# A change to a kernel

A Trainium2 kernel in raw Bass. Each change is traced through the code before it is run; then its result is given, and at the end why.

## The inputs

From the reference program:

~~~python
kernel_name = 'mk_audio_tower_d1_tok_audfeat512_r4_853c15'
~~~

The reference program's inputs, by name, type and shape:

~~~text
x: float32 [8, 64, 1000]
L0_tok_W1: float32 [202, 808]
L0_tok_b1: float32 [808]
L0_tok_W2: float32 [808, 128]
L0_tok_b2: float32 [128]
L0_attn_A: float32 [32, 32]
L0_attn_B: float32 [32, 128]
L0_attn_C: float32 [128, 32]
L0_attn_D: float32 [128]
L0_attn_log_dt: float32 [128]
L0_attn_W_out: float32 [128, 128]
L0_attn_b_out: float32 [128]
L0_ffn_Wuz: float32 [256, 128]
L0_ffn_buz: float32 [256]
L0_ffn_Wwz: float32 [256, 256]
L0_ffn_bwz: float32 [256]
L0_ffn_Wur: float32 [256, 128]
L0_ffn_bur: float32 [256]
L0_ffn_Wwr: float32 [256, 256]
L0_ffn_bwr: float32 [256]
L0_ffn_Wu: float32 [256, 128]
L0_ffn_bu: float32 [256]
L0_ffn_Ww: float32 [256, 256]
L0_ffn_bw: float32 [256]
L0_ffn_Wo: float32 [128, 256]
L0_ffn_bo: float32 [128]
~~~

## The kernel

This version passes the check below. Parts that the changes do not touch are left out, as marked.

~~~python
from contextlib import ExitStack
import concourse.bass as bass
from concourse import mybir
ALU = mybir.AluOpType
ACT = mybir.ActivationFunctionType
F32 = mybir.dt.float32
BF16 = mybir.dt.bfloat16
F16 = mybir.dt.float16
U32 = mybir.dt.uint32
AX = mybir.AxisListType.X
HALF_PI = 1.5707963267948966
# ... lines 12 to 29 stand in the diff
    KP = dft.shape[0]
    PATCH = 2 * KP
    NS = LEN // PATCH
    NF = PATCH // 2 + 1
    T = NC * NS
    NT = T * NB
    HID = W1.shape[1]
    DM = W2.shape[1]
    N = A.shape[0]
    H = Wwz.shape[0]
    KH = H // 128
    CH = 16
    CT = CH * NB
    NCH = T // CH
    MC = -(-HID // 128)
    ML = HID - 128 * (MC - 1)
    NP = 4
    CP = NC // NP
    PT = CP * NS * NB
    HT = PT // 2
    QS = (-(-PT // CT) + 1) // 2, (PT // CT) // 2
    NG = 2 * NP
# ... lines 52 to 54 left out
    with ExitStack() as ctx:
        def sb(name, shape, dt=F32):
            return ctx.enter_context(nc.sbuf_tensor(name, shape, dt))
        def sem(name):
            return ctx.enter_context(nc.semaphore(name))
        x_sb = sb("x_sb", [128, NP, LEN])
        dft_sb = sb("dft_sb", [KP, 2, 2, NF])
        ident = sb("ident", [128, 128])
        ident_bf = sb("ident_bf", [128, 128], BF16)
        patT = sb("patT", [KP, 2, PT])
        magT = sb("magT", [NF, NT])
        angT = sb("angT", [NF, NT])
        absre = sb("absre", [NF, PT])
        imag = sb("imag", [NF, NP, PT])
        absim = sb("absim", [NF, NP, PT])
        neghalf = sb("neghalf", [NF, NP, PT])
        re2 = sb("re2", [NF, PT])
        im2 = sb("im2", [NF, PT])
        power = sb("power", [NF, PT])
        denom = sb("denom", [NF, PT])
        rdenom = sb("rdenom", [NF, PT])
# ... lines 76 to 78 left out
        bias_rows = sb("bias_rows", [32, 128])
        spare = sb("spare", [1, 3])
        biasT = sb("biasT", [128, 32])
        bsum = sb("bsum", [128, 3 * KH])
        gbias = sb("gbias", [128, 3 * KH])
# ... lines 84 to 99 left out
        Wout_sb = sb("Wout_sb", [128, DM])
        WoutT = sb("WoutT", [128, DM])
# ... lines 102 to 105 left out
        A_sb = sb("A_sb", [N, N])
        AT = sb("AT", [N, N])
        B_sb = sb("B_sb", [N, DM])
        dtrow = sb("dtrow", [1, DM])
        dtsum = sb("dtsum", [1, 1])
        dtcol = sb("dtcol", [128, 1])
# ... lines 112 to 117 left out
        eye = sb("eye", [128, N])
        eye2 = sb("eye2", [128, N])
        XY = sb("XY", [128, 2, N])
        Dn = sb("Dn", [128, N])
        AbarT = sb("AbarT", [128, N])
        BbarT = sb("BbarT", [DM, N])
# ... lines 124 to 131 left out
        WuT = sb("WuT", [128, 3 * KH, 128])
# ... lines 133 to 138 left out
        x2 = sb("x2", [128, DM])
        x2T = sb("x2T", [128, CT])
        gin = sb("gin", [128, CH, 3, KH * NB])
# ... lines 142 to 160 left out
        ps = ctx.enter_context(nc.psum_tensor("ps", [128, 8, 512], F32))
        def bank(i, p=128, w=512):
            return ps[0:p, i, 0:w]
# ... lines 164 to 173 left out
        ps_p = bank(2, 128, CT)
        ps_x = [bank(1, 128, CT), ps_p]
        ps_o = bank(7, 128, DM)
        x_in = [sem(f"x_in{g}") for g in range(NP)]
# ... lines 178 to 183 stand in the diff
        pool_passed = sem("pool_passed")
# ... lines 185 to 191 left out
        rden_done = sem("rden_done")
        fold_done = sem("fold_done")
        re_read = sem("re_read")
        im_read = sem("im_read")
        re2_im2 = sem("re2_im2")
        absim_done = sem("absim_done")
        power_done = sem("power_done")
        mag_done = sem("mag_done")
        den_done = sem("den_done")
        tang_done = sem("tang_done")
# ... lines 202 to 204 left out
        su_act = sem("su_act")
        su_dve = sem("su_dve")
        su_pool = sem("su_pool")
        su_pe = sem("su_pe")
        sq_psum = sem("sq_psum")
        b_psum = sem("b_psum")
        c_w_psum = sem("c_w_psum")
        wct_done = sem("wct_done")
        wT_done = sem("wT_done")
# ... lines 214 to 217 left out
        out_read = sem("out_read")
# ... lines 219 to 224 left out
        xT_copied = sem("xT_copied")
        h1b_done = sem("h1b_done")
        y0_psum = sem("y0_psum")
        y0_read = sem("y0_read")
# ... lines 229 to 231 left out
        xy_done = sem("xy_done")
        bar_done = sem("bar_done")
# ... lines 234 to 242 left out
        x2_done = sem("x2_done")
        x2T_psum = sem("x2T_psum")
        x2T_done = sem("x2T_done")
        gx_psum = sem("gx_psum")
        gin_done = sem("gin_done")
        gp_chain = sem("gp_chain")
# ... lines 249 to 267 left out
        res_done = sem("res_done")
# ... lines 269 to 275 stand in the diff
            return s0, s1, slice(128 * s0, 128 * s1)
        def group(n):
            return PT * (n // 2) + (n % 2) * GM, QS[n % 2]
        def msize(m):
            return 128 if m < MC - 1 else ML
        def gate_cols(m):
            return slice(m * NB, (m + 1) * NB)
        HALVES = 2 * NEWTON
        SLOTS, taken = {}, EARLY
        for n in range(NG):
            for m in range(MC):
                for slot in range(2):
                    if taken < HALVES and not (n in (2, 4) and slot == 1 and m in (XT_PIECE, SKIP_PIECE)):
# ... lines 289 to 304 stand in the diff
            return v.tensor_tensor_scan(out=dst, data0=coef[:].rearrange("p s i -> p (s i)"),
                                        data1=addend[:].rearrange("p s i -> p (s i)"), initial=0.0,
                                        op0=ALU.mult, op1=ALU.add)
# ... lines 308 to 331 left out
        def _(pool):
# ... lines 333 to 351 left out
            pool.dma_start(bias_rows[0:MC - 1, :],
                           b1[0:128 * (MC - 1)].rearrange("(m p) -> m p", p=128)).then_inc(rows_in, 16)
            pool.dma_start(bias_rows[MC - 1:MC, 0:ML],
                           b1[128 * (MC - 1):HID].rearrange("(m p) -> m p", m=1)).then_inc(rows_in, 16)
            for i, v in enumerate((bur, buz, bu, bwr, bwz, bw)):
                r = MC + KH * i
                pool.dma_start(bias_rows[r:r + KH, :],
# ... lines 359 to 373 stand in the diff
                pool.wait_ge(wT_done, g + 1)
                pool.tensor_scalar(part[0], src, W_CLAMP, -W_CLAMP, ALU.min, ALU.max).then_inc(wp_done, 1)
                pool.wait_ge(wp_done, 4 * g + 1)
                pool.tensor_tensor(wres[:], src, part[0], ALU.subtract).then_inc(wp_done, 1)
                pool.wait_ge(wp_done, 4 * g + 2)
                pool.tensor_copy(part[1], wres[:]).then_inc(wp_done, 1)
                pool.wait_ge(wp_done, 4 * g + 3)
                pool.tensor_tensor(part[2], wres[:], part[1], ALU.subtract).then_inc(wp_done, 1)
                pool.wait_ge(wp_done, 4 * g + 4)
            def tok_head(n):
                nq = group(n)[1]
                if n:
                    pool.wait_ge(y0_read, n)
                pool.wait_ge(out_read, n + 1)
                for q in range(nq):
                    last = pool.tensor_tensor(h1b[:, q, :], h1[:, q, :], bout_bc[:], ALU.add)
                last.then_inc(h1b_done, 1)
                pool.wait_ge(mv_done, n + 1)
# ... lines 392 to 412 stand in the diff
                src = gin[:, s0:s0 + CH // 2, g, :]
                part = [gparts[:, i, s0:s0 + CH // 2, g, :] for i in range(3)]
                pool.wait_ge(gin_done, 6 * c + 2 * g + 2)
                pool.sem_inc(pool_passed, 1)
                pool.tensor_copy(part[0], src).then_inc(gp_chain, 1)
                pool.wait_ge(gp_chain, base + 1)
# ... lines 419 to 424 left out
            def post(c):
                pool.wait_ge(mv2_done, c + 1)
                pool.sem_inc(pool_passed, 1)
                pool.tensor_scalar(vare2[:], mv2[:, 1:2], EPS, None, ALU.add).then_inc(ve2_done, 1)
                pool.wait_ge(ve2_done, c + 1)
                pool.tensor_tensor(rstd2[:], vare2[:], expo_ln[:, 0:1], ALU.pow).then_inc(rstd2_done, 1)
                pool.tensor_copy(hres[:, bass.ds(c * DM, DM)], h2[:]).then_inc(h2_stored, 1)
# ... lines 432 to 448 left out
            def body(c, first, last, first_store=False):
# ... lines 450 to 461 left out
                if not last:
# ... lines 463 to 472 stand in the diff
                body(c, False, False)
            body(NCH - 1, False, True)
            copy_states(NCH - 1, 1)
            result(NCH - 1, False)
# ... lines 477 to 492 stand in the diff
                if g and h == 0:
                    act.wait_ge(spec_psum, 2 * g)
                a.activation(patT[:, 0, cols], ps_patT(0, g, h)[:, 0:cols.stop - cols.start],
                             ACT.Copy).then_inc(patT0_copied, 1)
            def abs_re(g, h):
                act.wait_ge(spec_psum, 2 * g + h + 1)
                if g and h == 0:
                    act.wait_ge(ang_done, g)
# ... lines 501 to 519 stand in the diff
                a.activation(spare[:, i:i + 1], ones_row[:, 0:1], f)
            def newton(i):
                ps_nt, ps_nx = newton_bank(i)
                if i % 2 == 0:
                    act.wait_ge(nt_psum, i // 2 + 1)
                    a.activation(Dn[0:N, :], ps_nt, ACT.Copy).then_inc(dn_done, 1)
                else:
                    act.wait_ge(nx_psum, i // 2 + 1)
# ... lines 528 to 533 stand in the diff
            load_table(0, ACT.Sqrt)
# ... lines 535 to 538 left out
                abs_im(0, h)
# ... lines 540 to 558 stand in the diff
                a.activation(states[0:N, k * NB:(k + 1) * NB], ps_s[k // (CH // 2)][:, k1 * NB:(k1 + 1) * NB],
                             ACT.Tanh).then_inc(s_done, 1)
            def copy_weights(i):
                act.wait_ge(su_pe, 4 + i)
# ... lines 563 to 568 left out
                else:
# ... lines 570 to 572 left out
                    a.activation(WoT[:].rearrange("p a d -> p (a d)"), ps[:, b, 256:512], ACT.Copy,
                                 scale=1.0 / H_SCALE).then_inc(wT_done, 1)
            def copy_xT(n):
# ... lines 576 to 581 stand in the diff
                if (n, m, slot) in SCANS:
                    k = SCANS[n, m, slot]
                    ssm_tanh(k // CH, k % CH)
            for n in range(NG):
                nt = group(n)[1] * CT
                g = n // 2 + 1
                for m in range(MC):
# ... lines 589 to 592 left out
                    a.activation(hid[0:k, p % 2, 0:nt], ps_hid[p % 2][0:k, 0:nt], ACT.Gelu,
                                 bias=biasT[0:k, m:m + 1]).then_inc(gelu_done, 1)
# ... lines 595 to 611 left out
                    if n % 2 == 1 and g < NP and m == 2:
                        arctangent(g)
                    if n % 2 == 1 and g + 1 < NP and m in (4, 6):
# ... lines 615 to 642 stand in the diff
                    t = CH * c + j
# ... lines 644 to 647 left out
                    if scan_2 and j < CH - 1:
                        ssm_tanh(c + 2, j + 1)
                    if scan_3 and j == CH - 1:
# ... lines 651 to 656 stand in the diff
                        copy_gin(c + 1, j - GATES_AT - 1, False)
                    if out_before and j == LOGIT_AT + 1:
# ... lines 659 to 667 left out
            a.activation(tanh_o[:], logit[:], ACT.Tanh, scale=0.5).then_inc(tanho_done, 1)
# ... lines 669 to 679 stand in the diff
                if g and h == 0:
                    dve.wait_ge(spec_psum, 2 * g)
                v.tensor_scalar(patT[:, 1, cols], ps_patT(1, g, h)[:, 0:cols.stop - cols.start], 0.0, None,
                                ALU.add).then_inc(patT1_copied, 1)
            def read_spectra(g, h):
                cols = slice(h * HT, (h + 1) * HT)
                dve.wait_ge(spec_psum, 2 * g + h + 1)
                v.tensor_scalar(imag[:, g, cols], ps_im(g, h), 0.0, None, ALU.add).then_inc(im_read, 1)
                dve.wait_ge(absre_done, 2 * g + h + 1)
# ... lines 689 to 705 stand in the diff
                                ALU.bitwise_and).then_inc(sign_done, 1)
            def angle(g):
                dve.wait_ge(sign_done, g + 1)
# ... lines 709 to 720 stand in the diff
            dve.wait_ge(bf_ident, 3)
            dve.wait_ge(consts, 14)
            for i, src in enumerate((AT, A_sb)):
                v.scalar_tensor_tensor(out=Mt[:, i, :], in0=src[:], scalar=negdt[0:N, :], in1=eye[0:N, :],
                                       op0=ALU.mult, op1=ALU.add).then_inc(su_dve, 1)
# ... lines 726 to 741 left out
            dve.wait_ge(su_act, 4)
            v.tensor_tensor(bsum[:], biasT[:, MC:MC + 3 * KH], biasT[:, MC + 3 * KH:MC + 6 * KH],
                            ALU.add).then_inc(su_dve, 1)
            dve.wait_ge(su_dve, 12)
            v.tensor_scalar(gbias[:], bsum[:], G_SCALE, None, ALU.mult).then_inc(su_dve, 1)
# ... lines 747 to 762 stand in the diff
                if n:
                    dve.wait_ge(h1b_done, n)
# ... lines 765 to 770 stand in the diff
                last.then_inc(st_done, 1)
                dve.wait_ge(st_done, n + 1)
                for q in range(nq):
                    last = v.bn_aggr(mv[:, q, :], stats[:, q, :])
                last.then_inc(mv_done, 1)
            def norm(n):
                dve.wait_ge(rstd_done, n + 1)
                for q in range(group(n)[1]):
# ... lines 779 to 815 stand in the diff
                    dve.wait_ge(h2_stored, c)
                v.tensor_tensor(h2[:], ps_p, hres[:, bass.ds(c * DM, DM)], ALU.add).then_inc(h2_done, 1)
            def post_stats(c):
                dve.wait_ge(h2_done, c + 1)
                v.bn_stats(stats2[:], h2[:]).then_inc(st2_done, 1)
            def post_aggr(c):
                dve.wait_ge(st2_done, c + 1)
                dve.sem_inc(dve_passed, 1)
                v.bn_aggr(mv2[:], stats2[:]).then_inc(mv2_done, 1)
            def post_norm(c):
# ... lines 826 to 838 stand in the diff
                    h_prev = hseq[:, (j - 1) % CH, :, 1]
                    dve.wait_ge(r_done, t + 1)
                    v.scalar_tensor_tensor(out=rh_hi[:], in0=tanh_r[:], scalar=1.0, in1=h_prev,
                                           op0=ALU.add, op1=ALU.mult).then_inc(rh_hi_done, 1)
# ... lines 843 to 856 left out
                    if not first and j == CH // 2:
                        dve.wait_ge(hchunk_done, 2 * c)
                    scan(v, hseq[:, j].rearrange("p s i -> p (s i)")).then_inc(h_full, 1)
# ... lines 860 to 865 stand in the diff
                        post_stats(c + 1)
# ... lines 867 to 880 left out
        def _(pe):
            mm, tr = nc.tensor.matmul, nc.tensor.transpose
            def transposes(g, h):
                s0, s1, cols = patches(h)
                if h == 0:
                    pe.wait_ge(x_in[g], 16)
                if 2 * g + h > 1:
                    pe.wait_ge(patT0_copied, 2 * g + h)
                    pe.wait_ge(patT1_copied, 2 * g + h)
                for k in range(2):
                    for sg in range(s0, s1):
                        n0 = sg * PATCH + k * KP
                        last = tr(ps_patT(k, g, h)[:, (sg - s0) * 128:(sg - s0 + 1) * 128],
                                  x_sb[:, g, n0:n0 + KP], ident[:])
                last.then_inc(patT_psum, 1)
# ... lines 896 to 926 left out
            pe.wait_ge(su_dve, 2)
            pe.wait_ge(consts, 14)
            mm(bank(3)[:, 0:1], ones_row[:], dtsum[:], start=True, stop=True).then_inc(su_pe, 1)
            spectra(0, 0)
# ... lines 931 to 949 stand in the diff
            def ssm_step(c, k, first=False):
                if not first:
                    pe.wait_ge(s_done, CH * c + k)
                k0, k1 = (k - 1) % CH, k % (CH // 2)
                mm(ps_s[k // (CH // 2)][:, k1 * NB:(k1 + 1) * NB], AbarT[:], states[:, k0 * NB:(k0 + 1) * NB],
                   start=False, stop=(k1 == CH // 2 - 1), skip_group_check=True).then_inc(s_psum, 1)
            def ssm_out(c, first):
                pe.wait_ge(s_done, CH * (c + 1))
# ... lines 958 to 971 stand in the diff
                            last = tr(bank(b)[:, k * H + m * 128:k * H + (m + 1) * 128],
                                      wnat[:, i, m, k * 128:(k + 1) * 128], ident[:])
# ... lines 974 to 982 left out
                last.then_inc(su_pe, 1)
            def serial(n, m, slot):
                if (n, m, slot) in SLOTS:
# ... lines 986 to 1001 stand in the diff
                    ssm_step(k // CH, k % CH, k == 0)
            def up(n, m, half):
                t0, nq = group(n)
# ... lines 1005 to 1011 left out
            def down(n, m):
                nq = group(n)[1]
# ... lines 1014 to 1022 left out
                if m == MC - 1:
# ... lines 1024 to 1029 stand in the diff
            def skip(n):
                t0, nq = group(n)
                pe.wait_ge(xT_copied, n + 1)
                for q in range(nq):
                    last = mm(ps_row[:, q * DM:(q + 1) * DM], xlnT[:, t0 + q * CT:t0 + (q + 1) * CT], WDT[:],
                              start=(q == 0), stop=(q == nq - 1), skip_group_check=True)
                last.then_inc(y0_psum, 1)
            pe.wait_ge(su_dve, 15)
            for n in range(NG):
                g = n // 2 + 1
                shared = n % 2 == 0 and n < NG - 2 and n > 0
                if n % 2 == 0:
# ... lines 1042 to 1052 stand in the diff
                        if m == 0 and n:
                            wait_newton(SLOTS[n, 0, 0] - 1)
                        spectra(g, m // 2)
                    if n and m == XT_PIECE:
                        if shared:
                            wait_newton(SLOTS[n, m, 0])
                        transpose_x(n - 1)
                    if n and m == SKIP_PIECE:
# ... lines 1061 to 1066 stand in the diff
                        transpose_weights(WEIGHTS_AT[(n, m + 1) if m < MC - 1 else (n + 1, 0)])
                    if m:
                        down(n, m - 1)
# ... lines 1070 to 1091 stand in the diff
                for i in range(3):
                    mm(ps_gate[g], ident_bf[:], gparts[:, i, j, g, :], start=(i == 0), stop=False,
# ... lines 1094 to 1107 left out
            def output_product(c, k):
                if k == 0:
                    pe.wait_ge(hchunk_done, 2 * c + 2)
                last = mm(ps_o, hchunk[:, k].rearrange("p t b -> p (t b)"), WoT[:, k, :],
# ... lines 1112 to 1133 stand in the diff
                for j in range(CH):
# ... lines 1135 to 1138 left out
                    recur_hi(0, h_hi[:, :, 1])
# ... lines 1140 to 1146 stand in the diff
                    recur_lo(1, h_lo[:]).then_inc(z_psum, 1)
# ... lines 1148 to 1155 left out
                    if post_next or j < CH - 1:
# ... lines 1157 to 1159 left out
                        place_inputs(*nxt, 0)
# ... lines 1161 to 1166 stand in the diff
                        transpose_x2(c + 1)
# ... lines 1168 to 1194 left out
    both = np.stack([cos, sin], axis=1).reshape(2, _PATCH // 2, 2, _PATCH // 2 + 1)
# ... lines 1196 to 1214 left out
~~~

## The check

Each version is built for the chip and then run in the instruction-level simulator with its race detector on. The run must end, and the outputs must be finite and agree with the reference within bounds. A version can fail by a data race, a semaphore race, a deadlock, NaN or inf, wrong values, a read of memory that it has not written, or a refusal by the build. The simulator fills memory that was never written with NaN and refuses most reads of bytes that still belong to an earlier tile.

## Change 1, to the kernel above

~~~diff
--- before.py
+++ after.py
@@ -12,18 +12,19 @@
 TINY = 1e-30
 TINY_POWER = 1e-34
 EPS = 1e-5
-NEWTON = 50
-EARLY = 16
-XT_PIECE, SKIP_PIECE = 3, 5
-SCAN_PIECE = 3
-SCAN_AHEAD = 6
-WEIGHTS_AT = {(5, 2): 0, (5, 3): 1, (5, 5): 2, (6, 1): 3, (6, 2): 4}
-WEIGHT_BANKS = (0, 1, 3, 0, 1)
+NEWTON = 42
+EARLY = 14
+XT_PIECE, SKIP_PIECE = 4, 6
+SCAN_FROM = 5, 3
+WEIGHTS_AT = {(5, 3): 0, (5, 4): 1, (5, 5): 2, (5, 6): 3, (6, 0): 4}
+WEIGHT_BANKS = (1, 2, 1, 2, 1)
+FIRST_GATES = {2: (0, 1), 4: (2, 3), 6: (4, 5)}
 W_SCALE = 2.0 ** 8
 H_SCALE = 2.0 ** 14
 G_SCALE = W_SCALE * H_SCALE
 W_CLAMP = 60000.0
 OUT_AT, NORM_AT, TRANSPOSE_AT, LOGIT_AT, GATES_AT = 2, 4, 5, 6, 7
+LAST_ROWS_AT = 2
 def audio_tower(nc, x, W1, b1, W2, b2, A, Bm, C, D, log_dt, W_out, b_out,
                 Wuz, buz, Wwz, bwz, Wur, bur, Wwr, bwr, Wu, bu, Ww, bw, Wo, bo, dft, out):
     NB, NC, LEN = x.shape
@@ -178,6 +179,8 @@
         dft_in = sem("dft_in")
         tok_in = sem("tok_in")
         rows_in = sem("rows_in")
+        dt_in = sem("dt_in")
+        a_in = sem("a_in")
         ssm_in = sem("ssm_in")
         gru_in = sem("gru_in")
         consts = sem("consts")
@@ -269,7 +272,7 @@
         out_dma = sem("out_dma")
         def tile(t, g):
             return t[:, PT * g:PT * (g + 1)]
-        def half(t, h):
+        def half_of(t, h):
             return t[:, h * HT:(h + 1) * HT]
         def patches(h):
             s0, s1 = (0, S0) if h == 0 else (S0, NS)
@@ -289,16 +292,16 @@
                         SLOTS[n, m, slot] = taken
                         taken += 1
         SCANS, scanned = {}, 0
-        for n in (NG - 2, NG - 1):
+        for n in range(NG):
             for m in range(MC):
                 for slot in range(2):
-                    if (n, m) >= (NG - 2, SCAN_PIECE) and scanned < CH + SCAN_AHEAD:
+                    if (n, m) >= SCAN_FROM and scanned < 2 * CH:
                         SCANS[n, m, slot] = scanned
                         scanned += 1
-        assert taken == HALVES and (NG - 2, SCAN_PIECE - 1, 0) not in SLOTS
+        assert taken == HALVES and scanned == 2 * CH and (SCAN_FROM[0], SCAN_FROM[1] - 1, 0) not in SLOTS
         def newton_bank(i):
             at = [key[0] for key, j in SLOTS.items() if j == i]
-            b = 2 if at and (at[0] % 2 or at[0] >= NG - 2) else 7
+            b = 2 if at and (at[0] % 2) else 7
             return bank(b, N, N), bank(b, N, 2 * N)
         OUT_T = out.rearrange("b t d -> t b d")
         def scan(v, dst):
@@ -359,15 +362,15 @@
                                v.rearrange("(m p) -> m p", p=128)).then_inc(rows_in, 16)
             def tangent(g):
                 for h in range(2):
-                    v = half(absim[:, g, :], h)
+                    v = half_of(absim[:, g, :], h)
                     pool.wait_ge(rden_done, 2 * g + h + 1)
                     pool.wait_ge(absim_done, 2 * g + h + 1)
-                    pool.tensor_tensor(v, v, half(rdenom, h), ALU.mult).then_inc(tang_done, 1)
+                    pool.tensor_tensor(v, v, half_of(rdenom, h), ALU.mult).then_inc(tang_done, 1)
             def fold(g):
                 for h in range(2):
                     pool.wait_ge(atan_done, 2 * g + h + 1)
-                    pool.tensor_tensor(half(neghalf[:, g, :], h), half(absim[:, g, :], h),
-                                       half(neghalf[:, g, :], h), ALU.subtract).then_inc(fold_done, 1)
+                    pool.tensor_tensor(half_of(neghalf[:, g, :], h), half_of(absim[:, g, :], h),
+                                       half_of(neghalf[:, g, :], h), ALU.subtract).then_inc(fold_done, 1)
             def split_weights(g):
                 src = wT[:, g, :]
                 part = [w.rearrange("p k h -> p (k h)") for w in (w_first[:, g], w_rest[:, 0, g], w_rest[:, 1, g])]
@@ -392,21 +395,6 @@
                 pool.tensor_scalar(var_eps[:, 0:nq], mv[:, 0:nq, 1], EPS, None, ALU.add).then_inc(ve_done, 1)
                 pool.wait_ge(ve_done, n + 1)
                 pool.tensor_tensor(rstd[:, 0:nq], var_eps[:, 0:nq], expo_ln[:, 0:nq], ALU.pow).then_inc(rstd_done, 1)
-            tangent(0)
-            fold(0)
-            pool.wait_ge(su_act, 5)
-            for n in range(1, NG):
-                g = (n + 1) // 2
-                if n % 2 and g < NP:
-                    tangent(g)
-                tok_head(n - 1)
-                if n % 2 and g < NP:
-                    fold(g)
-                if n == NG - 2:
-                    split_weights(0)
-                    split_weights(1)
-                if n == NG - 1:
-                    split_weights(2)
             def split(c, half, g):
                 s0 = half * (CH // 2)
                 base = 24 * c + 12 * half + 4 * g
@@ -463,10 +451,26 @@
                     pool.wait_ge(c_psum, CH * c + CH // 2)
                     for g in range(3):
                         split(c + 1, 0, g)
-            post(0)
-            tok_head(NG - 1)
+            tangent(0)
+            fold(0)
+            pool.wait_ge(su_act, 5)
+            for n in range(1, NG):
+                g = (n + 1) // 2
+                if n % 2 and g < NP:
+                    tangent(g)
+                if n == NG - 1:
+                    post(0)
+                tok_head(n - 1)
+                if n % 2 and g < NP:
+                    fold(g)
+                if n == NG - 3:
+                    split_weights(0)
+                if n == NG - 2:
+                    split_weights(1)
+                    split_weights(2)
             for g in range(3):
                 split(0, 0, g)
+            tok_head(NG - 1)
             body(0, True, False)
             body(1, False, False, True)
             with pool.Fori(2, NCH - 1) as c:
@@ -477,16 +481,14 @@
         @block.scalar
         def _(act):
             a = nc.scalar
-            act.dma_start(dtrow[:], log_dt.rearrange("(a d) -> a d", a=1)).then_inc(ssm_in, 16)
-            act.dma_start(A_sb[:], A).then_inc(ssm_in, 16)
+            act.dma_start(dtrow[:], log_dt.rearrange("(a d) -> a d", a=1)).then_inc(dt_in, 16)
+            act.dma_start(A_sb[:], A).then_inc(a_in, 16)
             act.dma_start(B_sb[:], Bm).then_inc(ssm_in, 16)
             act.dma_start(C_sb[:], C).then_inc(ssm_in, 16)
             act.dma_start(Dcol[:], D.rearrange("(d a) -> d a", a=1)).then_inc(ssm_in, 16)
             act.dma_start(Wout_sb[:], W_out).then_inc(ssm_in, 16)
             for i, v in enumerate((b2, b_out, bo)):
                 act.dma_start(vec_rows[:, i, :], v.rearrange("(a d) -> a d", a=1)).then_inc(ssm_in, 16)
-            act.wait_ge(ssm_in, 16 * 9)
-            a.activation(dtrow[:], dtrow[:], ACT.Exp).then_inc(su_act, 1)
             def copy_patches(g, h):
                 cols = patches(h)[2]
                 act.wait_ge(patT_psum, 2 * g + h + 1)
@@ -501,19 +503,19 @@
                 a.activation(absre[:, h * HT:(h + 1) * HT], ps_re(g, h), ACT.Abs).then_inc(absre_done, 1)
             def square_re(g, h):
                 act.wait_ge(absre_done, 2 * g + h + 1)
-                a.activation(half(re2, h), half(absre, h), ACT.Square).then_inc(re2_im2, 1)
+                a.activation(half_of(re2, h), half_of(absre, h), ACT.Square).then_inc(re2_im2, 1)
             def square_im(g, h):
                 act.wait_ge(im_read, 2 * g + h + 1)
-                a.activation(half(im2, h), half(imag[:, g, :], h), ACT.Square).then_inc(re2_im2, 1)
+                a.activation(half_of(im2, h), half_of(imag[:, g, :], h), ACT.Square).then_inc(re2_im2, 1)
             def abs_im(g, h):
-                a.activation(half(absim[:, g, :], h), half(imag[:, g, :], h), ACT.Abs).then_inc(absim_done, 1)
+                a.activation(half_of(absim[:, g, :], h), half_of(imag[:, g, :], h), ACT.Abs).then_inc(absim_done, 1)
             def magnitude(g):
                 for h in range(2):
                     act.wait_ge(power_done, 2 * g + h + 1)
-                    a.activation(half(tile(magT, g), h), half(power, h), ACT.Sqrt).then_inc(mag_done, 1)
+                    a.activation(half_of(tile(magT, g), h), half_of(power, h), ACT.Sqrt).then_inc(mag_done, 1)
             def arctangent(g):
                 for h in range(2):
-                    v = half(absim[:, g, :], h)
+                    v = half_of(absim[:, g, :], h)
                     act.wait_ge(tang_done, 2 * g + h + 1)
                     a.activation(v, v, ACT.Arctan).then_inc(atan_done, 1)
             def load_table(i, f):
@@ -528,6 +530,8 @@
                     a.activation(XY[0:N].rearrange("p a n -> p (a n)"), ps_nx, ACT.Copy).then_inc(xy_done, 1)
             for h in range(2):
                 copy_patches(0, h)
+            act.wait_ge(dt_in, 16)
+            a.activation(dtrow[:], dtrow[:], ACT.Exp).then_inc(su_act, 1)
             act.wait_ge(su_pe, 1)
             a.activation(dtcol[:], bank(3)[:, 0:1], ACT.Copy, scale=1.0 / DM).then_inc(su_act, 1)
             act.wait_ge(consts, 14)
@@ -540,19 +544,20 @@
             magnitude(0)
             load_table(1, ACT.Arctan)
             act.wait_ge(su_pe, 3)
-            a.activation(WoutT[:], bank(1)[:, 0:128], ACT.Copy).then_inc(su_act, 1)
-            a.activation(biasT[:], bank(0)[:, 0:32], ACT.Copy).then_inc(su_act, 1)
+            a.activation(WoutT[:], bank(5)[:, 0:128], ACT.Copy).then_inc(su_act, 1)
+            a.activation(biasT[:], bank(4)[:, 0:32], ACT.Copy).then_inc(su_act, 1)
             a.activation(b2_bc[:], bank(2)[:, 0:DM], ACT.Copy)
             a.activation(bout_bc[:], bank(2)[:, DM:2 * DM], ACT.Copy).then_inc(su_act, 1)
             a.activation(bo_bc[:], bank(2)[:, 2 * DM:3 * DM], ACT.Copy).then_inc(su_act, 1)
             for i in range(EARLY // 2):
                 newton(i)
+            copy_patches(1, 0)
             arctangent(0)
             load_table(2, ACT.Gelu)
             for i in range(EARLY // 2, EARLY):
                 newton(i)
-            for h in range(2):
-                copy_patches(1, h)
+                if i == EARLY // 2:
+                    copy_patches(1, 1)
             def ssm_tanh(c, k):
                 act.wait_ge(s_psum, CH * c + k + 1)
                 k1 = k % (CH // 2)
@@ -576,6 +581,17 @@
                 t0, nq = group(n)
                 act.wait_ge(xT_psum, n + 1)
                 a.activation(xlnT[:, t0:t0 + nq * CT], ps_row[:, 0:nq * CT], ACT.Copy).then_inc(xT_copied, 1)
+            def copy_x2T(c):
+                act.wait_ge(x2T_psum, c + 1)
+                a.activation(x2T[:], ps_p, ACT.Copy).then_inc(x2T_done, 1)
+            def copy_gin(c, i, first):
+                g, m = i // KH, i % KH
+                act.wait_ge(gx_psum, 3 * KH * c + i + 1)
+                if not first and i == 0:
+                    act.wait_ge(gp_chain, 24 * c)
+                a.activation(gin[:, :, g, gate_cols(m)],
+                             ps_x[i % 2].rearrange("p (t b) -> p t b", b=NB),
+                             ACT.Identity, bias=gbias[:, i:i + 1]).then_inc(gin_done, 1)
             def serial(n, m, slot):
                 if (n, m, slot) in SLOTS:
                     newton(SLOTS[n, m, slot])
@@ -615,28 +631,16 @@
                         copy_patches(g + 1, m // 2 - 2)
                     if (n, m) in WEIGHTS_AT:
                         copy_weights(WEIGHTS_AT[n, m])
-                    if n == NG - 2 and m == SCAN_PIECE - 1:
+                    if n == NG - 1 and m == 1:
+                        copy_x2T(0)
+                    if n == NG - 1 and m - 1 in FIRST_GATES:
+                        for i in FIRST_GATES[m - 1]:
+                            copy_gin(0, i, True)
+                    if (n, m + 1) == SCAN_FROM:
                         act.wait_ge(c_w_psum, 1)
                         a.activation(WCT[:], bank(3)[0:N, 0:DM], ACT.Copy).then_inc(wct_done, 1)
-            def copy_x2T(c):
-                act.wait_ge(x2T_psum, c + 1)
-                a.activation(x2T[:], ps_p, ACT.Copy).then_inc(x2T_done, 1)
-            def copy_gin(c, i, first):
-                g, m = i // KH, i % KH
-                act.wait_ge(gx_psum, 3 * KH * c + i + 1)
-                if not first and i == 0:
-                    act.wait_ge(gp_chain, 24 * c)
-                a.activation(gin[:, :, g, gate_cols(m)],
-                             ps_x[i % 2].rearrange("p (t b) -> p t b", b=NB),
-                             ACT.Identity, bias=gbias[:, i:i + 1]).then_inc(gin_done, 1)
-            copy_x2T(0)
-            copy_xT(NG - 1)
-            for i in range(3 * KH):
-                if CH + SCAN_AHEAD + i < 2 * CH:
-                    ssm_tanh(1, SCAN_AHEAD + i)
+            for i in FIRST_GATES[MC - 1]:
                 copy_gin(0, i, True)
-            for k in range(SCAN_AHEAD + 3 * KH, CH):
-                ssm_tanh(1, k)
             ssm_tanh(2, 0)
             def body(c, out_before, post_next, scan_2, scan_3):
                 for j in range(CH):
@@ -651,6 +655,8 @@
                         ssm_tanh(c + 3, 0)
                     act.wait_ge(c_psum, t + 1)
                     a.activation(addend[:, :, 0], ps_gate[2], ACT.Tanh, scale=1.0 / G_SCALE).then_inc(c_done, 1)
+                    if not out_before and j == LAST_ROWS_AT + 1:
+                        copy_xT(NG - 1)
                     if post_next and j == TRANSPOSE_AT + 1:
                         copy_x2T(c + 1)
                     if post_next and 0 <= j - GATES_AT - 1 < 3 * KH:
@@ -669,11 +675,6 @@
         @block.vector
         def _(dve):
             v = nc.vector
-            dve.wait_ge(su_act, 1)
-            v.tensor_scalar(dtrow[:], dtrow[:], 1e-4, 1.0, ALU.max, ALU.min).then_inc(su_dve, 1)
-            dve.wait_ge(su_dve, 1)
-            v.reduce_sum(dtsum[:], dtrow[:], AX).then_inc(su_dve, 1)
-            v.transpose(AT[:], A_sb[:]).then_inc(su_dve, 1)
             def copy_patches(g, h):
                 cols = patches(h)[2]
                 dve.wait_ge(patT_psum, 2 * g + h + 1)
@@ -689,17 +690,17 @@
                 v.tensor_scalar(neghalf[:, g, cols], ps_re(g, h), 0.0, HALF_PI, ALU.is_lt, ALU.mult).then_inc(re_read, 1)
             def add_power(g, h):
                 dve.wait_ge(re2_im2, 4 * g + 2 * h + 2)
-                v.scalar_tensor_tensor(out=half(power, h), in0=half(re2, h), scalar=TINY_POWER,
-                                       in1=half(im2, h), op0=ALU.max, op1=ALU.add).then_inc(power_done, 1)
+                v.scalar_tensor_tensor(out=half_of(power, h), in0=half_of(re2, h), scalar=TINY_POWER,
+                                       in1=half_of(im2, h), op0=ALU.max, op1=ALU.add).then_inc(power_done, 1)
             def denominator(g):
                 for h in range(2):
                     dve.wait_ge(mag_done, 2 * g + h + 1)
-                    v.scalar_tensor_tensor(out=half(denom, h), in0=half(absre, h), scalar=TINY,
-                                           in1=half(tile(magT, g), h), op0=ALU.max,
+                    v.scalar_tensor_tensor(out=half_of(denom, h), in0=half_of(absre, h), scalar=TINY,
+                                           in1=half_of(tile(magT, g), h), op0=ALU.max,
                                            op1=ALU.add).then_inc(den_done, 1)
                 for h in range(2):
                     dve.wait_ge(den_done, 2 * g + h + 1)
-                    v.reciprocal(half(rdenom, h), half(denom, h)).then_inc(rden_done, 1)
+                    v.reciprocal(half_of(rdenom, h), half_of(denom, h)).then_inc(rden_done, 1)
             def sign(g):
                 dve.wait_ge(absim_done, 2 * g + 2)
                 v.tensor_scalar(imag[:, g, :].bitcast(U32), imag[:, g, :].bitcast(U32), 0x80000000, None,
@@ -709,12 +710,18 @@
                 for h in range(2):
                     dve.wait_ge(fold_done, 2 * g + h + 1)
                     last = v.scalar_tensor_tensor(
-                        out=half(tile(angT, g), h).bitcast(U32), in0=half(neghalf[:, g, :], h).bitcast(U32),
-                        scalar=0x7fffffff, in1=half(imag[:, g, :], h).bitcast(U32),
+                        out=half_of(tile(angT, g), h).bitcast(U32), in0=half_of(neghalf[:, g, :], h).bitcast(U32),
+                        scalar=0x7fffffff, in1=half_of(imag[:, g, :], h).bitcast(U32),
                         op0=ALU.bitwise_and, op1=ALU.bitwise_or)
                 last.then_inc(ang_done, 1)
             for h in range(2):
                 copy_patches(0, h)
+            dve.wait_ge(su_act, 1)
+            v.tensor_scalar(dtrow[:], dtrow[:], 1e-4, 1.0, ALU.max, ALU.min).then_inc(su_dve, 1)
+            dve.wait_ge(su_dve, 1)
+            v.reduce_sum(dtsum[:], dtrow[:], AX).then_inc(su_dve, 1)
+            dve.wait_ge(a_in, 16)
+            v.transpose(AT[:], A_sb[:]).then_inc(su_dve, 1)
             dve.wait_ge(su_act, 2)
             v.tensor_scalar(negdt[:], dtcol[:], -0.5, None, ALU.mult).then_inc(su_dve, 1)
             dve.wait_ge(su_dve, 4)
@@ -747,16 +754,16 @@
             v.tensor_scalar(WDT[:], WoutT[:], Dcol[:, 0:1], None, ALU.mult).then_inc(su_dve, 1)
             dve.wait_ge(tok_in, 48)
             v.tensor_scalar(W1_sb[:, 1, :], W1_sb[:, 1, :], 2.0, None, ALU.mult).then_inc(su_dve, 1)
+            copy_patches(1, 0)
             angle(0)
-            for h in range(2):
-                copy_patches(1, h)
+            copy_patches(1, 1)
             def residual(n):
                 t0, nq = group(n)
                 dve.wait_ge(y0_psum, n + 1)
                 dve.wait_ge(h1b_done, n + 1)
                 v.tensor_tensor(hres[:, t0:t0 + nq * DM], ps_row[:, 0:nq * DM],
                                 h1b[:, 0:nq, :].rearrange("p q d -> p (q d)"), ALU.add).then_inc(y0_read, 1)
-            def moments(n):
+            def add_rows(n):
                 nq = group(n)[1]
                 dve.wait_ge(out_psum, n + 1)
                 dve.wait_ge(su_act, 5)
@@ -765,6 +772,8 @@
                 for q in range(nq):
                     last = v.tensor_tensor(h1[:, q, :], ps_out[:, q * DM:(q + 1) * DM], b2_bc[:], ALU.add)
                 last.then_inc(out_read, 1)
+            def moments(n):
+                nq = group(n)[1]
                 dve.wait_ge(out_read, n + 1)
                 for q in range(nq):
                     last = v.bn_stats(stats[:, q, :], h1[:, q, :])
@@ -779,37 +788,6 @@
                     last = v.tensor_scalar(xln[:, q, :], h1[:, q, :], mv[:, q, 0:1], rstd[:, q:q + 1],
                                            ALU.subtract, ALU.mult)
                 last.then_inc(xln_done, 1)
-            def discretize():
-                dve.wait_ge(xy_done, NEWTON)
-                v.scalar_tensor_tensor(out=AbarT[0:N, :], in0=XY[0:N, 1, :], scalar=2.0, in1=eye[0:N, :],
-                                       op0=ALU.mult, op1=ALU.subtract).then_inc(bar_done, 1)
-                dve.wait_ge(b_psum, 1)
-                v.tensor_scalar(BbarT[:], bank(2)[:, 0:N], dtcol[:, 0:1], None, ALU.mult).then_inc(bar_done, 1)
-            for n in range(NG):
-                g = n // 2 + 1
-                if n:
-                    moments(n - 1)
-                if n % 2 == 0 and g < NP:
-                    read_spectra(g, 0)
-                if n:
-                    norm(n - 1)
-                if n == NG - 2:
-                    discretize()
-                if n % 2 == 0 and g < NP:
-                    add_power(g, 0)
-                    read_spectra(g, 1)
-                    add_power(g, 1)
-                if n % 2 == 1 and g < NP:
-                    sign(g)
-                    if g + 1 < NP:
-                        copy_patches(g + 1, 0)
-                    angle(g)
-                if n:
-                    residual(n - 1)
-                if n % 2 == 0 and g < NP:
-                    denominator(g)
-                if n % 2 == 1 and g + 1 < NP:
-                    copy_patches(g + 1, 1)
             def post_h2(c, first):
                 dve.wait_ge(p_psum, c + 1)
                 if not first:
@@ -826,13 +804,43 @@
                 dve.wait_ge(rstd2_done, c + 1)
                 v.tensor_scalar(x2[:], h2[:], mv2[:, 0:1], rstd2[:, 0:1], ALU.subtract,
                                 ALU.mult).then_inc(x2_done, 1)
-            post_h2(0, True)
-            post_stats(0)
-            post_aggr(0)
-            moments(NG - 1)
-            post_norm(0)
-            norm(NG - 1)
-            residual(NG - 1)
+            def discretize():
+                dve.wait_ge(xy_done, NEWTON)
+                v.scalar_tensor_tensor(out=AbarT[0:N, :], in0=XY[0:N, 1, :], scalar=2.0, in1=eye[0:N, :],
+                                       op0=ALU.mult, op1=ALU.subtract).then_inc(bar_done, 1)
+                dve.wait_ge(b_psum, 1)
+                v.tensor_scalar(BbarT[:], bank(2)[:, 0:N], dtcol[:, 0:1], None, ALU.mult).then_inc(bar_done, 1)
+            for n in range(NG):
+                g = n // 2 + 1
+                if n == NG - 1:
+                    post_norm(0)
+                if n:
+                    add_rows(n - 1)
+                    moments(n - 1)
+                    norm(n - 1)
+                if n == SCAN_FROM[0]:
+                    discretize()
+                if n % 2 == 0 and g < NP:
+                    read_spectra(g, 0)
+                    add_power(g, 0)
+                    read_spectra(g, 1)
+                    add_power(g, 1)
+                if n % 2 == 1 and g < NP:
+                    sign(g)
+                    if g + 1 < NP:
+                        copy_patches(g + 1, 0)
+                    angle(g)
+                if n:
+                    residual(n - 1)
+                if n == NG - 2:
+                    post_h2(0, True)
+                    post_stats(0)
+                    post_aggr(0)
+                if n % 2 == 0 and g < NP:
+                    denominator(g)
+                if n % 2 == 1 and g + 1 < NP:
+                    copy_patches(g + 1, 1)
+            add_rows(NG - 1)
             def body(c, first, last):
                 for j in range(CH):
                     t = CH * c + j
@@ -860,6 +868,12 @@
                     dve.wait_ge(h_full, t + 1)
                     v.tensor_tensor(h_lo[:], hseq[:, j, :, 1], h_hi[:, :, 1],
                                     ALU.subtract).then_inc(h_lo_done, 1)
+                    if first and j == 0:
+                        moments(NG - 1)
+                    if first and j == LAST_ROWS_AT - 1:
+                        norm(NG - 1)
+                    if first and j == LAST_ROWS_AT + 3:
+                        residual(NG - 1)
                     if not last and j == 0:
                         post_h2(c + 1, False)
                     if not last and j == 1:
@@ -931,19 +945,21 @@
             pe.wait_ge(su_dve, 9)
             mm(bank(5)[0:N, 0:1], ones_sq[:], sqsum[:], start=True, stop=True).then_inc(sq_psum, 1)
             spectra(0, 1)
+            transposes(1, 0)
+            pe.wait_ge(ssm_in, 16 * 7)
             pe.wait_ge(re_read, 1)
             mm(bank(2)[:, 0:3 * DM], ones_row[:], vec_rows[:].rearrange("p a d -> p (a d)"),
                start=True, stop=True).then_inc(su_pe, 1)
             pe.wait_ge(rows_in, 16 * 8)
-            tr(bank(0)[:, 0:32], bias_rows[:], ident[0:32, 0:32])
-            tr(bank(1)[:, 0:128], Wout_sb[:], ident[:]).then_inc(su_pe, 1)
             pe.wait_ge(su_dve, 11)
+            tr(bank(4)[:, 0:32], bias_rows[:], ident[0:32, 0:32])
+            tr(bank(5)[:, 0:128], Wout_sb[:], ident[:]).then_inc(su_pe, 1)
             pe.wait_ge(im_read, 2)
             for i in range(EARLY):
                 newton(i)
+                if i == EARLY // 2:
+                    transposes(1, 1)
             pe.wait_ge(su_act, 6)
-            for h in range(2):
-                transposes(1, h)
             def ssm_input(c, half):
                 mm(ps_s[half], BbarT[:], xlnT[:, bass.ds(c * CT + half * (CT // 2), CT // 2)], start=True,
                    stop=False, skip_group_check=True)
@@ -958,14 +974,25 @@
                 if not first:
                     pe.wait_ge(gin_done, 3 * KH * c)
                 mm(ps_p, states[0:N, :], WCT[:], start=True, stop=True).then_inc(p_psum, 1)
+            def transpose_x2(c):
+                pe.wait_ge(x2_done, c + 1)
+                tr(ps_p, x2[:], ident[:]).then_inc(x2T_psum, 1)
+            def gate_inputs(c, i, first):
+                if i == 0:
+                    pe.wait_ge(x2T_done, c + 1)
+                    if not first:
+                        pe.wait_ge(gin_done, 3 * KH * c)
+                if i >= 2:
+                    pe.wait_ge(gin_done, 3 * KH * c + i - 1)
+                mm(ps_x[i % 2], WuT[:, i, :], x2T[:], start=True, stop=True).then_inc(gx_psum, 1)
             def transpose_weights(i):
                 b = WEIGHT_BANKS[i]
                 if i == 0:
                     pe.wait_ge(gru_in, 16 * 7)
                     pe.wait_ge(re_read, 2 * NP)
                     pe.wait_ge(im_read, 2 * NP)
-                if i >= 3:
-                    pe.wait_ge(wT_done, i - 2)
+                if i >= 2:
+                    pe.wait_ge(wT_done, i - 1)
                 if i < 3:
                     for k in range(KH):
                         for m in range(KH):
@@ -986,16 +1013,18 @@
                     i = SLOTS[n, m, slot]
                     if n % 2 and (m, slot) == (0, 0):
                         pe.wait_ge(re_read, min(n + 3, 2 * NP))
+                    if n and n % 2 == 0 and (m, slot) == (0, 0):
+                        pe.wait_ge(y0_read, n - 1)
                     newton(i)
                 if (n, m, slot) in SCANS:
                     k = SCANS[n, m, slot]
                     if k == 0:
                         pe.wait_ge(bar_done, 2)
-                        pe.wait_ge(wT_done, 5)
                         pe.wait_ge(wct_done, 1)
                         ssm_input(0, 0)
                         ssm_input(0, 1)
                     if k == CH:
+                        pe.wait_ge(wT_done, 5)
                         ssm_out(0, True)
                         ssm_input(1, 0)
                         ssm_input(1, 1)
@@ -1024,6 +1053,8 @@
                     last.then_inc(out_psum, 1)
             def transpose_x(n):
                 pe.wait_ge(xln_done, n + 1)
+                if n:
+                    pe.wait_ge(y0_read, n)
                 for q in range(group(n)[1]):
                     last = tr(ps_row[:, q * 128:(q + 1) * 128], xln[:, q, :], ident[:])
                 last.then_inc(xT_psum, 1)
@@ -1042,11 +1073,8 @@
                     pe.wait_ge(ang_done, n // 2 + 1)
                 for m in range(MC):
                     up(n, m, 0)
-                    if n and m in (XT_PIECE + 1, SKIP_PIECE + 1):
-                        if m == XT_PIECE + 1:
-                            pe.wait_ge(xT_copied, n)
-                        else:
-                            pe.wait_ge(y0_read, n)
+                    if shared and m == XT_PIECE + 1:
+                        pe.wait_ge(xT_copied, n)
                     serial(n, m, 0)
                     up(n, m, 1)
                     if n % 2 == 0 and g < NP and m in (0, 2):
@@ -1061,6 +1089,11 @@
                         if shared:
                             wait_newton(SLOTS[n, m, 0])
                         skip(n - 1)
+                    if n == NG - 1 and m == 0:
+                        transpose_x2(0)
+                    if n == NG - 1 and m in FIRST_GATES:
+                        for i in FIRST_GATES[m]:
+                            gate_inputs(0, i, True)
                     if n % 2 == 1 and g + 1 < NP and m in (3, 5):
                         transposes(g + 1, (m - 3) // 2)
                     if (n, m + 1) in WEIGHTS_AT or (m == MC - 1 and (n + 1, 0) in WEIGHTS_AT):
@@ -1070,22 +1103,11 @@
                     elif n:
                         down(n - 1, MC - 1)
                     serial(n, m, 1)
-                    if n == NG - 2 and m == SCAN_PIECE - 1:
+                    if (n, m + 1) == SCAN_FROM:
                         pe.wait_ge(xy_done, NEWTON)
                         mm(bank(2)[:, 0:N], B_sb[:], XY[0:N, 1, :], start=True, stop=True).then_inc(b_psum, 1)
                         mm(bank(3)[0:N, 0:DM], C_sb[:], WoutT[:], start=True, stop=True).then_inc(c_w_psum, 1)
             down(NG - 1, MC - 1)
-            def transpose_x2(c):
-                pe.wait_ge(x2_done, c + 1)
-                tr(ps_p, x2[:], ident[:]).then_inc(x2T_psum, 1)
-            def gate_inputs(c, i, first):
-                if i == 0:
-                    pe.wait_ge(x2T_done, c + 1)
-                    if not first:
-                        pe.wait_ge(gin_done, 3 * KH * c)
-                if i >= 2:
-                    pe.wait_ge(gin_done, 3 * KH * c + i - 1)
-                mm(ps_x[i % 2], WuT[:, i, :], x2T[:], start=True, stop=True).then_inc(gx_psum, 1)
             def place_inputs(c, j, g):
                 if j % (CH // 2) == 0:
                     pe.wait_ge(gp_chain, 24 * c + 12 * (j // (CH // 2)) + 4 * g + 4)
@@ -1112,22 +1134,11 @@
                           start=k == 0, stop=k == KH - 1)
                 if k == KH - 1:
                     last.then_inc(o_psum, 1)
-            transpose_x2(0)
-            transpose_x(NG - 1)
-            for i in range(3 * KH):
-                if SCAN_AHEAD + i < CH:
-                    ssm_step(1, SCAN_AHEAD + i)
-                gate_inputs(0, i, True)
-                if i == 1:
-                    skip(NG - 1)
-            for k in range(SCAN_AHEAD + 3 * KH, CH):
-                ssm_step(1, k)
             ssm_out(1, False)
             ssm_input(2, 0)
             ssm_input(2, 1)
             ssm_step(2, 0)
             pe.wait_ge(wp_done, 12)
-            pe.wait_ge(out_read, NG)
             place_inputs(0, 0, 0)
             place_inputs(0, 0, 1)
             def body(c, out_before, post_next, scan_2, scan_3):
@@ -1140,7 +1151,9 @@
                     if not start_of_all:
                         pe.wait_ge(h_lo_done, t)
                     recur_lo(0, h_lo[:]).then_inc(r_psum, 1)
-                    if not start_of_all:
+                    if start_of_all:
+                        pe.wait_ge(out_read, NG)
+                    else:
                         pe.wait_ge(c_done, t)
                     place_inputs(c, j, 2)
                     recur_hi(1, h_hi[:, :, 1])
@@ -1161,6 +1174,10 @@
                         place_inputs(*nxt, 1)
                     if scan_2 and out_before and j == 1:
                         ssm_input(c + 2, 1)
+                    if not out_before and j == LAST_ROWS_AT:
+                        transpose_x(NG - 1)
+                    if not out_before and j == LAST_ROWS_AT + 2:
+                        skip(NG - 1)
                     if out_before and j in (OUT_AT, OUT_AT + 1):
                         output_product(c - 1, j - OUT_AT)
                     if post_next and j == TRANSPOSE_AT:
~~~

### Trace

1. The hunks in order.
 - Constants: NEWTON 50→42, EARLY 16→14, pieces moved to 4 and 6, SCAN_FROM (5,3), WEIGHTS_AT and WEIGHT_BANKS changed, FIRST_GATES and LAST_ROWS_AT added.
 - New semaphores `dt_in`, `a_in`; `half` renamed `half_of`.
 - SCANS now holds 2*CH steps; `newton_bank` uses bank 2 on every odd group, else bank 7.
 - Pool: the group loop moves after `body`; `post(0)` is placed before `tok_head(NG - 2)`; weight splits at n = 5 and 6; `tok_head(NG - 1)` after `split(0, 0, g)`.
 - Scalar: dtrow and A get their own semaphores; Exp is moved after the first patch copies; WoutT and biasT are read from banks 5 and 4; patches(1, h) are interleaved with Newton; `copy_x2T(0)` and gates are moved into group 7; `copy_xT(7)` goes into the body.
 - Vector: dt chain moved; moments split into `add_rows` and `moments`; the first post moved to n = 6 and 7; discretize at n = 5; the last rows moved into body.
 - Tensor: matching moves; waits on `y0_read`, `wT_done`, `out_read` changed.

2. Slots. HALVES = 84, 14 early, so 70 are needed. `FIRST_GATES[MC - 1]` must have a key; the key set is 2, 4, 6 in the printed constant. `for i in FIRST_GATES[MC - 1]` is evaluated, and HID = 808 gives MC = 7, so the key 6 is found. Groups 0 to 4 then have 5*14 = 70 slots, less 4 excluded = 66. Group 5 gives (5,0,0), (5,0,1), (5,1,0), (5,1,1): 70. So the last is (5,1,1), and `(SCAN_FROM[0], SCAN_FROM[1] - 1, 0)` = (5,2,0) is not in SLOTS; the assert holds. SKIP_PIECE = 6 = MC - 1 agrees.

3. Scans from (5,3): group 5 has 4*2 = 8, group 6 has 14, giving 22, and group 7 the next 10: m = 0 to 4. Total 32 = 2*CH; the assert holds. k = 16 falls at 16 - 8 = 8 into group 6, i.e. (6,4,0).

4. Names and input semaphores. ssm_in now counts B, C, D, Wout and three vectors: 7, and the new PE wait is `16 * 7`, a full total. Does Vector read B_sb, Dcol before it lands? WDT reads Dcol and WoutT; WoutT follows PE's ssm_in wait through su_pe 3, su_act. B_sb and C_sb are read by PE after its own wait. dtrow waits `dt_in`, A waits `a_in`. STT in Mt reads A_sb on Vector after its wait; this closes.

5. su_act order: Exp 1, dtcol 2, then WoutT, biasT, b2/bout, bo: 3 to 6. PE `su_act 6` stays. su_dve order: max/min 1, sum 2, transpose 3, negdt 4; unchanged. Could the dt chain cycle with patches? PE runs transposes(0, h), whose start lines are partly hidden, then waits su_dve 2, needing Exp on Scalar, which follows copy_patches(0, h), which needs only those transposes. No cycle is printed.

6. Early patch pass. PE order: spectra(0,1), transposes(1,0), then bank 2 rows. transposes(1,0) waits patT0_copied 2 and patT1_copied 2; both come from copy_patches(0, 1), early. Copying for (1,0) sits on Scalar after 7 Newton halves, with `act.wait_ge(spec_psum, 2)`. On Vector, copy_patches(1,0) sits before angle(0). transposes(1,1) waits patT copies 3: PE has it after newton(7). Scalar's copy_patches(1,0) follows newton(6), whose psum PE has issued. Vector's copy_patches(1,0) has no need for Newton from PE. PE then reaches newton(8), which needs xy/dn of newton(7). Scalar issues arctangent(0) first, waiting for Pool's tangent(0), which needs rden from denominator(0) on Vector, earlier. Then newton(7), copy_patches(1,1), whose transposes were issued after PE newton(7). No cycle.

7. Bank clash of ps_patT(k, 1, h) with banks 4 and 5? The definition is left out. Setup uses bank 5 for sqsum and now 4, 5 for biasT and WoutT, after su_dve 11. The old order put transposes(1, h) after `su_act 6`; now transposes(1,0) runs before the bank 2 rows and before the WoutT read of bank 5. If ps_patT(·, 1, 0) used banks 4 or 5, the tr of bias_rows would overwrite. A deliberate move from 0, 1 to 4, 5 fits patT for group 1 in banks 0 and 1, but the mapping stands in omitted lines. PS spectra banks 2/3 are covered by re_read and im_read. Undecided by print, leaning clean.

8. Weight banks (1,2,1,2,1) at (5,3) to (6,0). Bank 2 is also Newton on odd groups until (5,1,1), then b_psum at (5,2), read by discretize. Transposition 0 is issued when (5, m+1) = (5,3), so m = 2, into bank 1. Transposition 1 goes to bank 2 at m = 3 and overwrites `bank(2)[:, 0:N]`, b_psum. Its reader is discretize's BbarT, bar_done 2. In m = 3, `serial(5, 3, 0)` comes first, with k = 0 and `pe.wait_ge(bar_done, 2)`. The order closes the overwrite.

9. Is discretize reachable? It is on Vector at n = 5 after norm(4), before `sign`, `angle`. g = 5//2+1 = 3 < 4, so sign(3) and angle(3) come after. PE in group 5 needs xy 42 at m = 2; Vector's work before is add_rows(4), needing out_psum 5, issued by down(4, 6) at n = 5, m = 0. norm(4) waits Pool rstd, tok_head(4), which in Pool's n = 5 iteration comes after tangent(3) and after `y0_read 4`. tangent(3) needs denominator(3), Vector n = 4. No loop.
 - Between the b_psum matmul and bar_done, residual(4) waits: y0_psum 5 from skip at (5, 6). Fine.

10. Weight copies and bank 1 reuse. `if i >= 2: wait wT_done i - 1`: i = 2 needs wT 1, i = 3 needs 2, i = 4 needs 3. Scalar copy_weights at (5,3)…; transposition i = 2 is issued in PE m = 4, copy 0 in Scalar m = 3. Closed. copy 3 at (5,6), copy 4 at (6,0). transposes_weights(4) is issued at m = MC - 1 of n = 5. First `ps_x` uses bank 1 and p uses bank 2 at ssm_out, guarded by `wT_done 5`. WuT consumers follow too. transpose 0 waits `re_read 8`, spectra(3) at n = 4: met.

11. ssm_out(0) at (6,4,0) waits s_done 16, then p_psum. Vector post_h2(0) at n = 6 after residual(5); residual(5) needs skip(5) at (6,6); after (6,4). Fine. hres rows for chunk 0 come from residual(0), which Vector's later `out_read` waits cover; h1b_done etc. fine. Pool post(0) is at n = 7 before tok_head(6): mv2_done comes from Vector n = 6 post_aggr. post writes hres from h2, rstd2. Vector n = 7: post_norm(0) waits rstd2; then x2. PE transpose_x2(0) at n = 7, m = 0, waits x2_done. down(6, 6) follows at m = 0, with out_psum for add_rows(6), which lies after post_norm. No cycle.

12. gx bank: FIRST_GATES at m = 2, 4, 6; gate_inputs(0) waits x2T_done 1. Scalar copy_x2T is at m = 1, gates copies at m = 3, 5 and the tail. gate 2 waits gin_done 1: Scalar after m = 3; gate 4 waits gin 3, copied at m = 5? Gates 2, 3 are issued at PE m = 4 and copied at Scalar m = 5; gate 4 issued at PE m = 6. Fine. Does PE m = 4 need ps_hid progress only to m = 3? Yes. ps_x[1] = ps_p bank 2 is overwritten by gate 1 after x2T_done. ssm_out(1) waits gin_done 6. Newton no longer uses it.

13. Body tail. add_rows(7) on Vector waits out_psum 8 and h1b-side reuse of h1: norm(6)'s read of h1 is covered through xln_done 7, which PE waits in transpose_x(6) before out_psum 8; tok_head(6)'s read of h1 precedes h1b_done 7, which `if n` waits in add_rows. PE at start waits out_read 8 before place_inputs(0,0,2), the bank 7 gate. transpose_x(7) at j = 2 needs xln 8: norm(7) is Vector j = 1, needing rstd 8 from Pool tok_head(7), which sits after split(0, 0, g). Splits need gin_done and tok_head(7) needs y0_read 7, out_read 8, mv_done 8. Vector moments(7) sits at j = 0. Pool's body(0) is later. OK. transpose_x for the last n uses ps_row, with skip at j = 4, copy_xT at Scalar j = 3, residual at Vector j = 5. ssm_input of chunks 14, 15 comes later. The `y0_read` wait in transpose_x guards ps_row.

14. Newton bank on even groups is 7, ps_row region? At (n,0,0) even, the new `y0_read n - 1` wait protects ps_row of the earlier odd group's skip. At n = 2 it asks for 1, skip(0) at (1,6), reader residual(0) on Vector n = 1. Odd-group transposes of x then enter bank 7 only after Newton leaves; n odd uses bank 2. transpose_x(n - 1) at (5,4) etc. waits y0_read n - 1. For odd n, Newton of the previous even group in bank 7: its last half is (4,6,1), and transposes at (5,4) come after many dependent newtons; closed. In shared groups, `wait_newton` closes each reuse, and slot 1 at those pieces is excluded. After transpose_x, the next Newton at (n, 5, 0) waits `xT_copied n`. After skip at (n, 6), no slot remains in the group; the next even group is covered by the wait of this step, and odd uses bank 2. Group 6 has no Newton.

15. Forecast: no count or wait disagrees. The riskiest new access is transposition 1 into bank 2 over the b_psum result, closed by `pe.wait_ge(bar_done, 2)` in the earlier serial slot. The remaining doubt is the hidden ps_patT mapping. The version is expected to pass.

Verdict before the run: it passes the check (chance of passing: 73 in 100).

### Result

The version passed the check.

## Why change 1 passed

A near version failed with a data race:

~~~text
PsumBankConflict: PSUM bank conflict (core 0): PE WRITE(ps) and the earlier DVE READ(ps) both use PSUM bank 7, partitions 0-31, and nothing orders them: the earlier instruction is DVE instruction #59 and engine PE is only synchronized with DVE instructions through #58.
Prior Instruction I-2049 : DVE TensorTensor wait:S[h1b_done]>=1 out=[dt.float32@hres_set:[[2560, 128], [1, 384]]] in=[dt.float32@ps_set+3584:[[4096, 128], [1, 384]], dt.float32@h1b_set:[[384, 128], [1, 384]]] op=AluOpType.add  update:S[y0_read]++1
[cut]
~~~

From that version to this one:

~~~diff
--- before.py
+++ after.py
@@ -17,7 +17,7 @@
 XT_PIECE, SKIP_PIECE = 4, 6
 SCAN_FROM = 5, 3
-WEIGHTS_AT = {(5, 4): 0, (5, 6): 1, (6, 1): 2, (6, 3): 3, (6, 5): 4}
+WEIGHTS_AT = {(5, 3): 0, (5, 4): 1, (5, 5): 2, (5, 6): 3, (6, 0): 4}
 WEIGHT_BANKS = (1, 2, 1, 2, 1)
-FIRST_GATES = {1: (0, 1), 3: (2, 3), 5: (4, 5)}
+FIRST_GATES = {2: (0, 1), 4: (2, 3), 6: (4, 5)}
 W_SCALE = 2.0 ** 8
 H_SCALE = 2.0 ** 14
@@ -640,4 +640,6 @@
                         act.wait_ge(c_w_psum, 1)
                         a.activation(WCT[:], bank(3)[0:N, 0:DM], ACT.Copy).then_inc(wct_done, 1)
+            for i in FIRST_GATES[MC - 1]:
+                copy_gin(0, i, True)
             ssm_tanh(2, 0)
             def body(c, out_before, post_next, scan_2, scan_3):
@@ -990,6 +992,6 @@
                     pe.wait_ge(re_read, 2 * NP)
                     pe.wait_ge(im_read, 2 * NP)
-                if i >= 3:
-                    pe.wait_ge(wT_done, i - 2)
+                if i >= 2:
+                    pe.wait_ge(wT_done, i - 1)
                 if i < 3:
                     for k in range(KH):
@@ -1012,4 +1014,6 @@
                     if n % 2 and (m, slot) == (0, 0):
                         pe.wait_ge(re_read, min(n + 3, 2 * NP))
+                    if n and n % 2 == 0 and (m, slot) == (0, 0):
+                        pe.wait_ge(y0_read, n - 1)
                     newton(i)
                 if (n, m, slot) in SCANS:
~~~

The place most easily broken is PSUM bank 7. `skip(n - 1)` writes `ps_row`, Vector's `residual` reads it, and on even groups `newton_bank` puts the next Newton product there too.

The old kernel waited `y0_read, n` at `SKIP_PIECE + 1`, still inside the group. With `SKIP_PIECE` 6 and `MC` 7 that piece would be 7, past the last `m`, so the change drops the wait. `skip(0)` at (1,6) is then followed by the Newton half of (2,0,0).

This version closes it with `pe.wait_ge(y0_read, n - 1)` at slot (n,0,0) of even groups: 1 at n = 2, 3 at n = 4. Odd groups use bank 2, and `transpose_x` has its own `y0_read` wait.

The near version lacks that line. Its message names the DVE read: `wait:S[h1b_done]>=1`, update `y0_read`, input at `ps_set+3584`, that is 7 * 512, 384 columns. This is `residual(0)`. The PE instruction is cut; likely it is the Newton matmul at (2,0,0). PE was synchronized only through #58, the read is #59.

The message states the checker's rule. The Trainium skill's page on PSUM agrees: a TensorE write and a VectorE read of one bank and quadrant at once raise a hardware error, so semaphores must guard the bank.

The trace in hindsight. The forecast was right. Step 14 decided it: it found the bank 7 reuse and the new wait, 1 at n = 2 for `residual(0)`. Step 15 ranked the bank 2 overwrite as riskier; the near run broke at bank 7.

False in step 14: "its last half is (4,6,1)". That slot is excluded; the last is (4,6,0), which `skip(3)` covers by `wait_newton`.

False in step 13: "chunks 14, 15". The message's `hres` row is 2560 with 384 columns for three chunks, so 20 chunks, and group 7 holds 18 and 19.

False in step 9: `residual(4)` does not wait between the `b_psum` matmul and `bar_done`. Vector issues it after `discretize()`; placed before, it would deadlock, since PE waits `bar_done` at (5,3,0) and issues `skip(4)` only at (5,6).

Step 7 guessed the `ps_patT` banks. Step 13's "bank 7 gate" has no support: the message puts `ps_row` in bank 7, while `out_read` counts Vector's reads of `ps_out`, and the lines that place the gates are left out. The pass shows no conflict there in the simulator.

To carry over. When a piece index moves to the last piece of a group, check whether a wait placed one piece later still exists, and find what now orders the first write of the next group into the same PSUM bank after the last read.
